# A change to a kernel

A Trainium2 kernel in raw Bass for eight cores. Each change is traced through the code before it is run; then its result is given, and at the end why.

## The inputs

The reference program's inputs, by name, type and shape, before any split over the cores:

~~~text
x: float32 [4, 2048, 512]
ctx_1024: float32 [4, 77, 512]
mask_BxSxS2_ik0: int32 [4, 2048, 77]
L0_xattn_Wq: float32 [512, 512]
L0_xattn_bq: float32 [512]
L0_xattn_Wk: float32 [512, 512]
L0_xattn_bk: float32 [512]
L0_xattn_Wv: float32 [512, 512]
L0_xattn_bv: float32 [512]
L0_xattn_Wo: float32 [512, 512]
L0_xattn_bo: float32 [512]
L0_ffn_w_fc: float32 [2048, 512]
L0_ffn_b_fc: float32 [2048]
L0_ffn_w_proj: float32 [512, 2048]
L0_ffn_b_proj: float32 [512]
~~~

## The kernel

This version passes the check below. Parts that the changes do not touch are left out, as marked.

~~~python
from contextlib import ExitStack
import concourse.bass as bass
import numpy as np
from concourse import mybir
ALU = mybir.AluOpType
ACT = mybir.ActivationFunctionType
AX = mybir.AxisListType
F32 = mybir.dt.float32
BF16 = mybir.dt.bfloat16
I16 = mybir.dt.int16
I32 = mybir.dt.int32
P = 128
E = 512
HID = 2048
B, S, S2 = 4, 2048, 77
CORES = 8
CORE_ROWS = B * S // CORES
TILES = 4
GROUPS = CORE_ROWS // (TILES * P)
ALL_TILES = GROUPS * TILES
KC = E // P
HC = HID // P
BLK = 32
WIDE = HID
HALF = WIDE // 2
TURNS = E // P
W_RING = 4
Q_RING = 3
HQT_RING = 4
HID_RING = 4
LN_EPS = 1e-5
M_BITS = 3
EXP_BITS = 0x7F800000
HALF_BIT = 0x00400000
EXP_BITS_HI = 0x7F80
HALF_BIT_HI = 0x0040
SHRINK = 2.0 ** (M_BITS - 7)
MASKED = -3.0e38
CONSTS = (-0.5, LN_EPS, -1.0, -1.0 / E / float(np.sqrt(E)), -1.0 / E)
UNSCALE = SHRINK ** -2
ATTN_SCALE = 1.0 / float(np.sqrt(np.float32(E)))
PARTS = 3
BIAS_COLS = HC + KC
FIRST = WIDE // BLK - KC
HALF_ROWS = WIDE // BLK
STREAM = (
    ("wfc", 0), ("wfc", 1), ("wfc", 2), ("wfc", 3), ("wp", 0), ("x", 0), ("wp", 1), ("x", 1), ("hid", 0), ("wp", 2),
    ("x", 2), ("wp", 3), ("hid", 1), ("x", 3), ("hid", 2), ("hid", 3), ("hid", 4), ("hid", 5), ("hid", 6),
    ("hid", 7),
)
STEP = {job: i for i, job in enumerate(STREAM)}
W_JOBS = [job for job in STREAM if job[0] in ("wfc", "wp")]
HALVED = (
    ("wfc", 0), ("wfc", 2), ("wfc", 3), ("wp", 1), ("x", 1), ("wp", 2), ("wp", 3), ("hid", 3), ("hid", 4),
    ("hid", 5), ("hid", 6),
)
DMA_TURNED = (
    ("wp", 0), ("wp", 1), ("x", 1), ("hid", 0), ("wp", 2), ("x", 2), ("wp", 3), ("hid", 1), ("x", 3), ("hid", 2),
    ("hid", 3), ("hid", 4), ("hid", 5), ("hid", 6), ("hid", 7),
)
PE_TURNED = [job for job in STREAM if job not in DMA_TURNED]
LESSENED = [job for job in DMA_TURNED if job[0] != "hid"]
SUMMED = (0, 2, 3)
MEAN_ORDER = (0, 1, 4, 5, 6, 7)
SQUARE_ORDER = (0, 1, 5, 4, 7, 6)
STATS_ORDER = (2, 3)
AGGR_ORDER = (1,)
MIDDLE = -1
TURN_ORDER = (
# ... lines 70 to 76 left out
UNIT = {unit: k for k, unit in enumerate(TURN_ORDER)}
SEEDED = (3, 4, 6, 7)
JOBS = (
# ... lines 80 to 83 left out
JOB = {job: j for j, job in enumerate(JOBS)}
JOB_BANKS = 3
WARM = 30
def halves_of(job):
    return 2 if job in HALVED else 1
def sums_through(job, half=1):
    i = STEP[job]
    return sum(halves_of(other) for other in STREAM[:i]) + min(half + 1, halves_of(job))
def unit_done(job, unit):
    return UNIT[(*job, unit)] + 1
def turned_through(job):
    return max(k for (kind, n, _), k in UNIT.items() if (kind, n) == job) + 1
def less_through(job, half=1):
    k = LESSENED.index(job)
    return sum(halves_of(other) for other in LESSENED[:k]) + min(half + 1, halves_of(job))
def turn_count(job, half=1):
    count = 0
    for other in DMA_TURNED[DMA_TURNED.index(job) % 4:DMA_TURNED.index(job) + 1:4]:
        if half == 1 or halves_of(other) == 2:
            count += 16 * (WIDE // E // halves_of(other) if other[0] == "wp" else 1)
    return count
def need(eng, semaphore, count):
    if count > 0:
        eng.wait_ge(semaphore, count)
def spread(ap, n):
    p, b = ap.shape
    return ap.rearrange("p (b o) -> p b o", o=1).broadcast_to([p, b, n])
def xattn_ffn(nc, x, mask, ctxT, WkT, WqN, WvT, WoT, bq, bk, bv, bo, w_fc, b_fc, w_proj, b_proj, out):
    with ExitStack() as ctx:
        def sb(name, shape, dt):
            return ctx.enter_context(nc.sbuf_tensor(name, shape, dt))
        def ps(name, shape, dt):
            return ctx.enter_context(nc.psum_tensor(name, shape, dt))
        def sem(name):
            return ctx.enter_context(nc.semaphore(name))
        ident = sb("ident", [P, P], F32)
        identb = sb("identb", [P, P], BF16)
        spans = sb("spans", [P, WIDE], BF16)
        consts = sb("consts", [P, len(CONSTS)], F32)
        carry = sb("carry", [P, 2], F32)
        minus_mean = sb("minus_mean", [P, 1], F32)
        wfcT = sb("wfcT", [P, KC, HID], BF16)
        wpT = sb("wpT", [P, HC, E], BF16)
        bias_rest = sb("bias_rest", [P, BIAS_COLS], F32)
        bias_part = sb("bias_part", [P, PARTS, BIAS_COLS], BF16)
        bias_rows = sb("bias_rows", [P, HID + E], BF16)
        unscale_rows = sb("unscale_rows", [P, P], BF16)
        bo_rep = sb("bo_rep", [P, E], F32)
        bk_col = sb("bk_col", [P, KC], F32)
        bv_col = sb("bv_col", [P, KC], F32)
        bq_col = sb("bq_col", [P, KC], F32)
        table = sb("table", [P, 1], F32)
        ctx_in = sb("ctx_in", [P, KC, S2], F32)
        kT = sb("kT", [P, KC, S2], F32)
        vT = sb("vT", [P, KC, S2], F32)
        keysT = sb("keysT", [P, KC, S2], F32)
        key_mean = sb("key_mean", [P, S2], F32)
        key_bias = sb("key_bias", [P, S2], F32)
        vals = sb("vals", [S2, E], F32)
        xin = [sb(f"xin{g}", [P, TILES, E], F32) for g in range(GROUPS)]
        mask_in = [sb(f"mask_in{g}", [P, TILES * S2], I32) for g in range(GROUPS)]
        mask_add = [mask_in[g][:, :].bitcast(F32).rearrange("p (t k) -> p t k", k=S2) for g in range(GROUPS)]
# ... lines 146 to 154 left out
        probsT = [sb(f"probsT{g}", [S2, TILES * P], F32) for g in range(GROUPS)]
        x1 = [sb(f"x1_{g}", [P, TILES, E], F32) for g in range(GROUPS)]
        bn2 = sb("bn2", [P, ALL_TILES, 6], F32)
        mv2 = sb("mv2", [P, ALL_TILES, 2], F32)
# ... lines 159 to 167 left out
        hid = [sb(f"hid{i}", [P, WIDE // BLK, BLK], F32) for i in range(HID_RING)]
        q_top = sb("q_top", [P, 2, WIDE // BLK], F32)
        q_mid = sb("q_mid", [P, Q_RING, 2 * HALF_ROWS], F32)
        q_pair = sb("q_pair", [P, 2, WIDE // BLK, 2], I16)
        q_val = sb("q_val", [P, Q_RING, WIDE], BF16)
        q_away = sb("q_away", [P, 2, P], BF16)
        xqT = sb("xqT", [P, ALL_TILES, KC, P], BF16)
        members = sb("members", [P, FIRST + P], BF16)
        wp_sums = sb("wp_sums", [P, E], BF16)
        hid_away = sb("hid_away", [P, HQT_RING, P], BF16)
        hqT = sb("hqT", [P, HQT_RING, HC, P], BF16)
        xT = [hid[HID_RING - GROUPS + g].rearrange("p b j -> p (b j)")[:, 0:TILES * E]
              .rearrange("p (t c r) -> p t c r", t=TILES, c=KC) for g in range(GROUPS)]
        sums_raw = bo_rep
        bfc = w_in[:, 0, :]
        squared = ctx_in.rearrange("p c k -> p (c k)").bitcast(BF16)[:, 0:E]
        wk = xT[1].rearrange("p t c r -> p (t c r)").rearrange("p (c f) -> p c f", c=KC)
        wq = x1[0].rearrange("p t e -> p (t e)").rearrange("p (c f) -> p c f", c=KC)
        wv = x1[1].rearrange("p t e -> p (t e)").rearrange("p (c f) -> p c f", c=KC)
        wo = hqT[:, 0:2, :, :].rearrange("p i c r -> p (i c r)").bitcast(F32).rearrange("p (c f) -> p c f", c=KC)
        fc_ps = [ps(f"fc_ps{i}", [P, HALF], F32) for i in range(2)]
        turn_ps = [ps(f"turn_ps{i}", [P, E], F32) for i in range(2)]
        proj_ps = ps("proj_ps", [P, E], F32)
        attn_ps = ps("attn_ps", [P, E], F32)
        av_banks = (attn_ps, proj_ps)
        proj_banks = (proj_ps, attn_ps)
        job_banks = [fc_ps[0][:, 0:E], fc_ps[0][:, E:HALF], fc_ps[1][:, 0:E]]
        warm_bank = fc_ps[1][:, E:HALF]
        ident_step, ident_ready, const_ready, mean_ready = (
            sem(n) for n in ("ident_step", "ident_ready", "const_ready", "mean_ready"))
        rows_in, bo_loaded, bias_in, bias_rep_in = (
            sem(n) for n in ("rows_in", "bo_loaded", "bias_in", "bias_rep_in"))
        ctx_loaded, wk_loaded, wq_loaded, wv_loaded, wo_loaded = (
            sem(f"{n}_loaded") for n in ("ctx", "wk", "wq", "wv", "wo"))
        w_loaded = [sem(f"w_loaded{i}") for i in range(W_RING)]
        parts_loaded = [[*(sem(f"part_loaded{n}_{r}") for r in range(WIDE // E - 1)), w_loaded[n]] for n in range(W_RING)]
        x_ahead = sem("x_ahead")
        x_loaded = [sem(f"x_loaded{g}") for g in range(GROUPS)]
        mask_loaded = [sem(f"mask_loaded{g}") for g in range(GROUPS)]
        job_done, job_out, keys_centred = (sem(n) for n in ("job_done", "job_out", "keys_centred"))
        vals_done, vals_ready = sem("vals_done"), sem("vals_ready")
        mask_step, mask_ready = [sem(f"mask_step{g}") for g in range(GROUPS)], sem("mask_ready")
        ln1_stats, ln1_mv, ln1_var, rstd1_ready = (sem(n) for n in ("ln1_stats", "ln1_mv", "ln1_var", "rstd1_ready"))
        sc_done, sc_scaled = sem("sc_done"), sem("sc_scaled")
        pt_done, probs_ready, av_done, av_out = (sem(n) for n in ("pt_done", "probs_ready", "av_done", "av_out"))
        sc_masked, sc_max, exp_done = (sem(n) for n in ("sc_masked", "sc_max", "exp_done"))
        any_key, live_step, live_ready = sem("any_key"), sem("live_step"), sem("live_ready")
        sum_live, rsum_ready, probs_scaled = sem("sum_live"), sem("rsum_ready"), sem("probs_scaled")
        rest_in, part_cut, rest_less, unscale_ready = (
            sem(n) for n in ("rest_in", "part_cut", "rest_less", "unscale_ready"))
        av_primed, av_seeded = [sem(f"av_primed{i}") for i in range(2)], sem("av_seeded")
        ln2_stats, ln2_mv, ln2_var, ln2_rstd, ln2_ready = (
            sem(n) for n in ("ln2_stats", "ln2_mv", "ln2_var", "ln2_rstd", "ln2_ready"))
        xn_done = sem("xn_done")
        q_max, q_middle, q_pairs, q_sum, q_less, spans_ready = (
            sem(n) for n in ("q_max", "q_middle", "q_pairs", "q_sum", "q_less", "spans_ready"))
        dma_turned = [[sem(f"dma_turned{i}_{half}") for half in range(2)] for i in range(4)]
        turned, turned_out = sem("turned"), sem("turned_out")
        away_zeroed, rows_zeroed = sem("away_zeroed"), sem("rows_zeroed")
        members_step, members_ready, sums_high, sums_cut, sums_ready = (
            sem(n) for n in ("members_step", "members_ready", "sums_high", "sums_cut", "sums_ready"))
# ... lines 229 to 236 left out
        wp_g = w_proj.rearrange("(r p) (u k) -> u p r k", p=P, k=E)
        def tile_of(T):
            return T // TILES, T % TILES
        def blocks_of(job):
            return (HALF if job[0] == "x" else WIDE) // BLK
        block = ctx.enter_context(nc.Block())
        @block.sync
        def _(sp):
            def load_weights(n):
                kind, u = W_JOBS[n]
                if n >= W_RING:
                    sp.wait_ge(q_sum, sums_through(W_JOBS[n - W_RING]))
                slot = w_in[:, n % W_RING, :]
                if n < len(parts_loaded):
                    for r, semaphore in enumerate(parts_loaded[n]):
                        sp.dma_start(slot[:, r * E:(r + 1) * E], wfc_g[u][:, r, :]).then_inc(semaphore, 16)
                else:
                    source = (wfc_g if kind == "wfc" else wp_g)[u]
                    sp.dma_start(slot.rearrange("p (r k) -> p r k", k=E), source).then_inc(w_loaded[n % W_RING], 16)
            def turn(job, half=None):
                kind, n = job
                i = STEP[job]
                done = dma_turned[DMA_TURNED.index(job) % 4][1 if half is None else half]
                if job in LESSENED:
                    sp.wait_ge(q_less, less_through(job, half or 0))
                else:
                    sp.wait_ge(q_sum, sums_through(job, half or 0))
                if kind == "wp":
                    for r in range(WIDE // E) if half is None else (2 * half, 2 * half + 1):
                        sp.dma_start_transpose(wpT[:, n * KC:(n + 1) * KC, r * P:(r + 1) * P],
                                               q_val[:, i % Q_RING, r * E:(r + 1) * E]).then_inc(done, 16)
                elif kind == "x":
                    tiles = slice(0, 2) if half is None else slice(half, half + 1)
                    sp.dma_start_transpose(
                        xqT[:, 2 * n + tiles.start:2 * n + tiles.stop, :, :].rearrange("p t c r -> p (t c) r"),
                        q_val[:, i % Q_RING, tiles.start * E:tiles.stop * E]).then_inc(done, 16)
                else:
                    if n < 2:
                        sp.wait_ge(vals_done, 1)
                    need(sp, proj_done, n - HQT_RING + 1)
                    c = slice(0, HC) if half is None else slice(half * HC // 2, (half + 1) * HC // 2)
                    sp.dma_start_transpose(hqT[:, n % HQT_RING, c, :], q_val[:, i % Q_RING, c.start * P:c.stop * P])\
                        .then_inc(done, 16)
            def store(T):
                g, t = tile_of(T)
                sp.wait_ge(proj_out, T + 1)
                sp.dma_start(out_g[g][:, t, :], x1[g][:, t, :]).then_inc(stored[T % 2], 16)
            def bias_to_rows(r):
                for first, n, left in ((0, HC, 0), (HC, KC, HID)):
                    sp.dma_start(bias_rows[r:r + 1, left:left + n * P].rearrange("o (p c) -> o p c", c=n),
                                 bias_part[:, r, first:first + n]).then_inc(bias_in, 16)
            load_weights(0)
            sp.dma_start(ctx_in[:, :, :], ctxT).then_inc(ctx_loaded, 16)
            sp.dma_start(wk, WkT).then_inc(wk_loaded, 16)
            for a, b in ((bk_col, bk), (bq_col, bq), (bv_col, bv)):
                sp.dma_start(a[:, :], b).then_inc(rows_in, 16)
            sp.dma_start(xin[0][:, 0:2, :], x_g[0][:, 0:2, :]).then_inc(x_ahead, 16)
            sp.dma_start(wq, WqN).then_inc(wq_loaded, 16)
            load_weights(1)
            sp.dma_start(xin[0][:, 2:TILES, :], x_g[0][:, 2:TILES, :]).then_inc(x_loaded[0], 16)
            sp.dma_start(mask_in[0][:, :], mask_g[0]).then_inc(mask_loaded[0], 16)
            sp.dma_start(wv, WvT).then_inc(wv_loaded, 16)
            load_weights(2)
            sp.dma_start(wo, WoT).then_inc(wo_loaded, 16)
            sp.dma_start(xin[1][:, :, :], x_g[1]).then_inc(x_loaded[1], 16)
            sp.dma_start(bo_rep[0:S2, :], bo.rearrange("(a n) -> a n", a=1).broadcast_to([S2, E])).then_inc(bo_loaded, 16)
            load_weights(3)
            load_weights(4)
            sp.dma_start(bias_rest[:, 0:HC], b_fc.rearrange("(p c) -> p c", c=HC)).then_inc(rest_in, 16)
            sp.dma_start(bias_rest[:, HC:BIAS_COLS], b_proj.rearrange("(p c) -> p c", c=KC)).then_inc(rest_in, 16)
            load_weights(5)
            sp.dma_start(mask_in[1][:, :], mask_g[1]).then_inc(mask_loaded[1], 16)
            for r in range(PARTS):
                sp.wait_ge(part_cut, r + 1)
                sp.wait_ge(rows_zeroed, 1)
                bias_to_rows(r)
            load_weights(6)
            load_weights(7)
            sp.wait_ge(q_sum, sums_through(W_JOBS[W_RING]))
            sp.dma_start(bfc[:, :], b_fc.rearrange("(a n) -> a n", a=1).broadcast_to([P, HID])).then_inc(bias_rep_in, 16)
            turn(("wp", 0))
            turn(("wp", 1), 0)
            turn(("wp", 1), 1)
            turn(("x", 1), 0)
            turn(("x", 1), 1)
            turn(("hid", 0))
            turn(("wp", 2), 0)
            turn(("wp", 2), 1)
            turn(("x", 2))
            turn(("wp", 3), 0)
            turn(("wp", 3), 1)
            turn(("hid", 1))
            turn(("x", 3))
            turn(("hid", 2))
            turn(("hid", 3), 0)
            store(0)
# ... lines 333 to 347 left out
            for s in stored:
                sp.wait_ge(s, 16 * (ALL_TILES // 2))
        @block.gpsimd
        def _(pool):
            def mask_bias(g):
                pool.wait_ge(mask_step[g], 1)
                pool.wait_ge(job_out, JOB["key_bias", 0] + 1)
                nc.gpsimd.tensor_tensor(
                    mask_add[g][:, :, :], mask_add[g][:, :, :],
                    key_bias[:, :].rearrange("p (o k) -> p o k", o=1).broadcast_to([P, TILES, S2]), ALU.add)\
                    .then_inc(mask_ready, 1)
            def centre_keys():
                pool.wait_ge(job_out, JOB["key_mean", 0] + 1)
                nc.gpsimd.tensor_tensor(
                    keysT[:, :, :], keysT[:, :, :],
                    key_mean[:, :].rearrange("p (o k) -> p o k", o=1).broadcast_to([P, KC, S2]), ALU.add)\
                    .then_inc(keys_centred, 1)
            def inverse_root1(g):
                r = slice(g * TILES, (g + 1) * TILES)
                pool.wait_ge(ln1_mv, (g + 1) * TILES)
                nc.gpsimd.tensor_tensor(var1[:, r], mv1[:, r, 1], consts[:, 1:2].broadcast_to([P, TILES]), ALU.add)\
                    .then_inc(ln1_var, 1)
                pool.wait_ge(ln1_var, g + 1)
                nc.gpsimd.tensor_tensor(rstd1[:, r], var1[:, r], consts[:, 0:1].broadcast_to([P, TILES]), ALU.pow)\
                    .then_inc(rstd1_ready, 1)
            def scores_masked(g):
                pool.wait_ge(sc_scaled, g + 1)
                pool.wait_ge(mask_ready, g + 1)
                nc.gpsimd.tensor_tensor(sc[g][:, :, :], sc[g][:, :, :], mask_add[g][:, :, :], ALU.add)\
                    .then_inc(sc_masked, 1)
            def sums_split(p):
                r = slice(HALF_ROWS + p * BLK, HALF_ROWS + (p + 1) * BLK)
                pool.wait_ge(turned_out, UNIT["sums", p, 0] + 1)
                nc.gpsimd.tensor_copy(wp_sums[r, :], sums_raw[r, :]).then_inc(sums_cut, 1)
                pool.wait_ge(sums_cut, p + 1)
                nc.gpsimd.tensor_tensor(wp_sums[r, :], sums_raw[r, :], wp_sums[r, :], ALU.subtract).then_inc(sums_ready, 1)
                pool.wait_ge(sums_ready, p + 1)
            def alive(g):
                r = slice(g * TILES, (g + 1) * TILES)
                pool.wait_ge(any_key, g + 1)
                nc.gpsimd.tensor_tensor(live[:, 1, r], live[:, 0, r], consts[:, 2:3].broadcast_to([P, TILES]), ALU.pow)\
                    .then_inc(live_step, 1)
                pool.wait_ge(live_step, g + 1)
                nc.gpsimd.tensor_tensor(live[:, 2, r], live[:, 1, r], live[:, 0, r], ALU.mult).then_inc(live_ready, 1)
            def minus_mean2(T):
                c = slice(T, T + 1)
                pool.wait_ge(av_out, T + 1)
                nc.gpsimd.tensor_tensor(centre2[:, c], sum2[:, c], consts[:, 3:4], ALU.mult).then_inc(mean2_ready, 1)
                nc.gpsimd.tensor_tensor(nmean2[:, c], sum2[:, c], consts[:, 4:5], ALU.mult).then_inc(nmean2_step, 1)
            def inverse_root2(n):
                r = slice(2 * n, 2 * n + 2)
                if n in SUMMED:
                    pool.wait_ge(squares_done, max(SQUARE_ORDER.index(T) for T in (2 * n, 2 * n + 1)) + 1)
                    nc.gpsimd.tensor_tensor(var2[:, r], sumsq2[:, r], consts[:, 1:2].broadcast_to([P, 2]), ALU.add)\
                        .then_inc(ln2_var, 2)
                else:
                    pool.wait_ge(ln2_mv, 2 * (AGGR_ORDER.index(n) + 1))
                    nc.gpsimd.tensor_tensor(var2[:, r], mv2[:, r, 1], consts[:, 1:2].broadcast_to([P, 2]), ALU.add)\
                        .then_inc(ln2_var, 1)
                    nc.gpsimd.tensor_tensor(nmean2[:, r], mv2[:, r, 0], consts[:, 2:3].broadcast_to([P, 2]), ALU.mult)\
                        .then_inc(ln2_var, 1)
                pool.wait_ge(ln2_var, 2 * n + 2)
                nc.gpsimd.tensor_tensor(rstd2[:, r], var2[:, r], consts[:, 0:1].broadcast_to([P, 2]), ALU.pow)\
                    .then_inc(ln2_rstd, 1)
                pool.wait_ge(ln2_rstd, n + 1)
                if n in SUMMED:
                    pool.wait_ge(nmean2_step, max(MEAN_ORDER.index(T) for T in (2 * n, 2 * n + 1)) + 1)
                nc.gpsimd.tensor_tensor(shift2[:, r], nmean2[:, r], rstd2[:, r], ALU.mult).then_inc(ln2_ready, 1)
            def cut_bias(n):
                if n == 0:
                    pool.wait_ge(rest_in, 2 * 16)
                else:
                    pool.wait_ge(rest_less, n)
                nc.gpsimd.tensor_copy(bias_part[:, n, :], bias_rest[:, :]).then_inc(part_cut, 1)
                if n + 1 < PARTS:
                    pool.wait_ge(part_cut, n + 1)
                    nc.gpsimd.tensor_tensor(bias_rest[:, :], bias_rest[:, :], bias_part[:, n, :], ALU.subtract)\
                        .then_inc(rest_less, 1)
            nc.gpsimd.memset(ident[:, :], 0.0).then_inc(ident_step, 1)
            pool.wait_ge(ident_step, 1)
            nc.gpsimd.affine_select(out=ident[:, :], in_=ident[:, :], compare_op=ALU.not_equal, fill=1.0,
                                    base=0, pattern=[[-1, P]], channel_multiplier=1).then_inc(ident_ready, 1)
            nc.gpsimd.memset(minus_mean[:, :], -1.0 / E).then_inc(mean_ready, 1)
            pool.wait_ge(const_ready, 1)
            nc.gpsimd.memset(q_away[:, :, :], 0.0).then_inc(away_zeroed, 1)
            nc.gpsimd.memset(bias_rows[:, :], 0.0).then_inc(rows_zeroed, 1)
            nc.gpsimd.memset(unscale_rows[:, :], 1.0 / UNSCALE).then_inc(unscale_ready, 1)
            nc.gpsimd.memset(members[:, :], 0.0).then_inc(members_step, 1)
            pool.wait_ge(members_step, 1)
            for i in range(2 * KC):
                a, col = i // 2, FIRST + i // 2 + i % 2 * HALF_ROWS
                need(pool, members_ready, i)
                nc.gpsimd.memset(members[a * BLK:(a + 1) * BLK, col:col + 1], 1.0).then_inc(members_ready, 1)
            pool.wait_ge(members_ready, 2 * KC)
            pool.wait_ge(unscale_ready, 1)
            centre_keys()
            mask_bias(0)
            inverse_root1(0)
            scores_masked(0)
            alive(0)
            inverse_root1(1)
            minus_mean2(0)
            for n in range(PARTS):
                cut_bias(n)
            minus_mean2(1)
            inverse_root2(0)
            mask_bias(1)
            scores_masked(1)
            inverse_root2(1)
            alive(1)
            minus_mean2(4)
            minus_mean2(5)
            inverse_root2(2)
            minus_mean2(6)
            minus_mean2(7)
            inverse_root2(3)
            sums_split(0)
            sums_split(1)
        @block.scalar
        def _(act):
            def job_away(kind, n):
                j = JOB[kind, n]
                act.wait_ge(job_done, j + 1)
                bank = job_banks[j % JOB_BANKS]
                keys = bank[:, 0:S2]
                if kind == "k":
                    o = nc.scalar.activation(kT[:, n, :], keys, ACT.Identity, bias=bk_col[:, n:n + 1])
                elif kind == "key_bias":
                    o = nc.scalar.activation(key_bias[:, :], keys, ACT.Copy, scale=ATTN_SCALE)
                elif kind == "keys":
                    o = nc.scalar.activation(keysT[:, n, :], keys, ACT.Copy, scale=ATTN_SCALE)
                elif kind == "key_mean":
                    o = nc.scalar.activation(key_mean[:, :], keys, ACT.Copy)
                elif kind == "v":
                    o = nc.scalar.activation(vT[:, n, :], keys, ACT.Identity, bias=bv_col[:, n:n + 1])
                else:
                    g, t = tile_of(n)
                    o = nc.scalar.activation(xT[g][:, t, :, :].rearrange("p c r -> p (c r)"), bank, ACT.Copy)
                o.then_inc(job_out, 1)
            def turn_away(job, unit):
                kind, n = job
                k = UNIT[kind, n, unit]
                act.wait_ge(turned, k + 1)
                if kind == "hid":
                    src = turn_ps[k % 2][:, :].bitcast(BF16).rearrange("p (c r) -> p c r", r=P)
# ... lines 493 to 501 left out
                else:
                    if n < 2:
                        act.wait_ge(vals_done, 1)
                    need(act, proj_done, n - HQT_RING + 1)
                    dst = hqT[:, n % HQT_RING, unit * HC // 2:(unit + 1) * HC // 2, :]
                nc.scalar.activation(dst, src, ACT.Copy).then_inc(turned_out, 1)
            def middle_away(job):
                kind, n = job
                k = UNIT[kind, n, MIDDLE]
                if kind == "hid":
                    need(act, proj_done, n - HQT_RING + 1)
                    act.wait_ge(turned, k + 1)
                    nc.scalar.activation(hid_away[:, n % HQT_RING, :], turn_ps[k % 2][:, 0:P], ACT.Copy, scale=-1.0)\
                        .then_inc(turned_out, 1)
                    return
                n = blocks_of(job)
                if STEP[job] == 0:
                    act.wait_ge(away_zeroed, 1)
                act.wait_ge(turned, k + 1)
                nc.scalar.activation(q_away[0:n, STEP[job] % 2, :], turn_ps[k % 2][0:n, 0:P], ACT.Copy, scale=-1.0)\
                    .then_inc(turned_out, 1)
            def sums_away(p):
                k = UNIT["sums", p, 0]
                act.wait_ge(turned, k + 1)
                act.wait_ge(vals_ready, 1)
                r = slice(p * BLK, (p + 1) * BLK)
                nc.scalar.activation(wp_sums[r, :], turn_ps[k % 2][r, :], ACT.Copy).then_inc(sums_high, 1)
                r = slice(HALF_ROWS + p * BLK, HALF_ROWS + (p + 1) * BLK)
                nc.scalar.activation(sums_raw[r, :], turn_ps[k % 2][r, :], ACT.Copy).then_inc(turned_out, 1)
            def exps(g):
                act.wait_ge(sc_max, g + 1)
                for t in range(TILES):
                    T = g * TILES + t
                    nc.scalar.activation(sc[g][:, t, :], sc[g][:, t, :], ACT.Exp, bias=nmax[:, T:T + 1],
                                         accum_out=ssum[:, T:T + 1]).then_inc(exp_done, 1)
            def probs_out(g):
                act.wait_ge(pt_done, g + 1)
                nc.scalar.activation(probsT[g][:, :], proj_ps[0:S2, :], ACT.Copy).then_inc(probs_ready, 1)
            def attn_seed(T):
                g, t = tile_of(T)
                if t < 2:
                    act.wait_ge(av_primed[t], g + 1)
                else:
                    act.wait_ge(av_out, T - 1)
                nc.scalar.activation(av_banks[t % 2][:, :], xin[g][:, t, :], ACT.Copy).then_inc(av_seeded, 1)
            def attn_out(T):
                g, t = tile_of(T)
                act.wait_ge(av_done, T + 1)
                if T // 2 in SUMMED:
                    o = nc.scalar.activation(x1[g][:, t, :], av_banks[t % 2][:, :], ACT.Copy, accum_out=sum2[:, T:T + 1])
                else:
                    o = nc.scalar.activation(x1[g][:, t, :], av_banks[t % 2][:, :], ACT.Copy)
                o.then_inc(av_out, 1)
            def squares(T):
                g, t = tile_of(T)
                act.wait_ge(mean2_ready, MEAN_ORDER.index(T) + 1)
                need(act, squares_done, SQUARE_ORDER.index(T))
                nc.scalar.activation(squared, x1[g][:, t, :], ACT.Square, bias=centre2[:, T:T + 1],
                                     scale=1.0 / float(np.sqrt(E)), accum_out=sumsq2[:, T:T + 1]).then_inc(squares_done, 1)
            def proj_seed(T):
                g, t = tile_of(T)
                if T < 2:
                    act.wait_ge(av_out, ALL_TILES)
                else:
                    act.wait_ge(proj_out, T - 1)
                nc.scalar.activation(proj_banks[T % 2][:, :], x1[g][:, t, :], ACT.Copy, scale=1.0 / UNSCALE)\
                    .then_inc(proj_seeded, 1)
            def normalize(T):
                g, t = tile_of(T)
                n = T // 2
                act.wait_ge(ln2_ready, n + 1)
                if n >= 2:
                    act.wait_ge(q_sum, sums_through(("x", n - 2)))
                blocks = slice(T % 2 * (E // BLK), (T % 2 + 1) * (E // BLK))
                nc.scalar.activation(xn[n % 2][:, blocks, :],
                                     x1[g][:, t, :].rearrange("p (b j) -> p b j", j=BLK), ACT.Identity,
                                     bias=shift2[:, T:T + 1], scale=rstd2[:, T:T + 1]).then_inc(xn_done, 1)
            def seed(T, u):
                act.wait_ge(staged, 2 * (T - 1) + u + 1)
                nc.scalar.activation(fc_ps[u][:, :], bfc[:, u * HALF:(u + 1) * HALF], ACT.Copy, scale=1.0 / UNSCALE)\
                    .then_inc(seeded, 1)
            def gelu(T, u):
                if T >= HID_RING:
                    act.wait_ge(q_sum, sums_through(("hid", T - HID_RING)))
                elif T >= HID_RING - GROUPS:
                    act.wait_ge(sc_done, (T - (HID_RING - GROUPS) + 1) * TILES)
                blocks = HALF // BLK
                act.wait_ge(fc_done, 2 * T + u + 1)
                nc.scalar.activation(hid[T % HID_RING][:, u * blocks:(u + 1) * blocks, :],
                                     fc_ps[u][:, :].rearrange("p (b j) -> p b j", j=BLK), ACT.Gelu, scale=UNSCALE)\
                    .then_inc(staged, 1)
            def projected(T):
                g, t = tile_of(T)
                act.wait_ge(proj_done, T + 1)
                nc.scalar.activation(x1[g][:, t, :], proj_banks[T % 2][:, :], ACT.Copy, scale=UNSCALE).then_inc(proj_out, 1)
            act.wait_ge(const_ready, 1)
            nc.scalar.activation(table[:, :], consts[:, 0:1], ACT.Exp)
            nc.scalar.activation(spans[:, :].rearrange("b (o j) -> b o j", j=BLK), spread(ident[:, 0:WIDE // BLK], BLK),
# ... lines 600 to 604 left out
            turn_away(("wfc", 0), 3)
            act.wait_ge(rows_in, 3 * 16)
            job_away("k", 0)
            job_away("k", 1)
# ... lines 609 to 679 left out
            gelu(2, 0)
            act.wait_ge(bias_rep_in, 16)
            seed(3, 0)
            attn_out(6)
# ... lines 684 to 733 left out
        def _(pe):
            def turn_middle(job):
                kind, n = job
                i, blocks = STEP[job], blocks_of(job)
                k = UNIT[kind, n, MIDDLE]
                pe.wait_ge(q_middle, i + 1)
                need(pe, turned_out, k - 1)
                if kind == "hid":
                    blocks = 2 * blocks
                upper = q_mid[:, i % Q_RING, 0:blocks].bitcast(BF16).rearrange("p (b h) -> p b h", h=2)[:, :, 1]
                nc.tensor.matmul(turn_ps[k % 2][0:blocks, 0:P], upper, identb[:, :], start=True, stop=True)\
                    .then_inc(turned, 1)
            def turn(job, unit):
                kind, n = job
                i = STEP[job]
                k = UNIT[kind, n, unit]
                if kind == "hid":
                    pe.wait_ge(q_sum, sums_through(job, unit * halves_of(job) // 2))
                    need(pe, turned_out, k - 1)
                    bank = turn_ps[k % 2][:, :].bitcast(BF16)
                    for j in range(HC // 2):
                        col = unit * HALF + j * P
                        mm = nc.tensor.transpose(bank[:, j * P:(j + 1) * P], q_val[:, i % Q_RING, col:col + P],
                                                 identb[:, :])
                    mm.then_inc(turned, 1)
                    return
                pe.wait_ge(q_sum, sums_through(job, unit * halves_of(job) // ((HALF if kind == "x" else WIDE) // E)))
                pe.wait_ge(turned_out, max(unit_done(job, MIDDLE), k - 1))
                if i == 0:
                    pe.wait_ge(spans_ready, 1)
                for j in range(TURNS):
                    col = unit * E + j * P
                    nc.tensor.matmul(turn_ps[k % 2][:, j * P:(j + 1) * P], q_val[:, i % Q_RING, col:col + P],
                                     identb[:, :], start=(j == 0), stop=False, skip_group_check=True)
                for j in range(TURNS):
                    col = unit * E + j * P
                    mm = nc.tensor.matmul(turn_ps[k % 2][:, j * P:(j + 1) * P], spans[:, col:col + P],
                                          q_away[:, i % 2, :], start=False, stop=(j == TURNS - 1), skip_group_check=True)
                mm.then_inc(turned, 1)
            def sums_of_wp(p):
                k = UNIT["sums", p, 0]
                pe.wait_ge(members_ready, 2 * KC)
                for n in (2 * p, 2 * p + 1):
                    wait_turned(("wp", n), WIDE // E - 1)
                need(pe, turned_out, k - 1)
                for i in range(2 * KC):
                    c = 2 * KC * p + i
                    rows = members[:, FIRST - KC * c:FIRST - KC * c + P]
                    mm = nc.tensor.matmul(turn_ps[k % 2][:, :], rows, wpT[:, c, :], start=(i == 0), stop=(i == 2 * KC - 1))
                mm.then_inc(turned, 1)
            def job(kind, n):
# ... lines 785 to 792 left out
                else:
                    for c in range(KC):
# ... lines 795 to 798 left out
                        elif kind == "keys":
                            left, right = wq[:, c, n * P:(n + 1) * P], kT[:, c, :]
                        elif kind == "key_mean":
                            left, right = minus_mean[:, :].broadcast_to([P, P]), keysT[:, c, :]
                        else:
                            left, right = wv[:, c, n * P:(n + 1) * P], ctx_in[:, c, :]
                        mm = nc.tensor.matmul(bank[:, 0:S2], left, right, start=(c == 0), stop=(c == KC - 1))
                mm.then_inc(job_done, 1)
            def values():
                pe.wait_ge(wo_loaded, 16)
                pe.wait_ge(job_out, JOB["v", KC - 1] + 1)
                for c in range(KC):
                    mm = nc.tensor.matmul(proj_ps[0:S2, :], vT[:, c, :], wo[:, c, :], start=(c == 0), stop=(c == KC - 1))
                mm.then_inc(vals_done, 1)
            def scores(T):
                g, t = tile_of(T)
                if g > 0:
                    pe.wait_ge(av_out, g * TILES - 1)
                pe.wait_ge(job_out, JOB["xT", T] + 1)
                pe.wait_ge(keys_centred, 1)
                for c in range(KC):
                    mm = nc.tensor.matmul(attn_ps[:, t * S2:(t + 1) * S2], xT[g][:, t, c, :], keysT[:, c, :],
                                          start=(c == 0), stop=(c == KC - 1))
                mm.then_inc(sc_done, 1)
            def probs_turned(g):
                if g == 0:
                    pe.wait_ge(vals_ready, 1)
                else:
                    pe.wait_ge(av_out, g * TILES)
                pe.wait_ge(probs_scaled, g + 1)
                for t in range(TILES):
                    mm = nc.tensor.transpose(proj_ps[0:S2, t * P:(t + 1) * P], sc[g][:, t, :], ident[:, :])
                mm.then_inc(pt_done, 1)
            def ready_bank(i, g):
                if i == 0:
                    pe.wait_ge(sc_scaled, g + 1)
                else:
                    pe.wait_ge(probs_ready, g + 1)
                nc.tensor.matmul(av_banks[i][:, :], identb[:, :],
                                 identb[:, :].rearrange("p (o n) -> p o n", o=1).broadcast_to([P, E // P, P]),
                                 start=True, stop=True).then_inc(av_primed[i], 1)
            def attend(T):
                g, t = tile_of(T)
                pe.wait_ge(probs_ready, g + 1)
                pe.wait_ge(av_seeded, T + 1)
                nc.tensor.matmul(av_banks[t % 2][:, :], probsT[g][:, t * P:(t + 1) * P], vals[:, :],
                                 start=False, stop=True, skip_group_check=True).then_inc(av_done, 1)
            def warm(products):
                for _ in range(products):
                    nc.tensor.matmul(warm_bank, identb[:, :],
                                     identb[:, :].rearrange("p (o n) -> p o n", o=1).broadcast_to([P, E // P, P]),
                                     start=True, stop=True)
            def wait_turned(job, unit):
                if job in PE_TURNED:
                    pe.wait_ge(turned_out, unit_done(job, unit // 2 if job[0] == "hid" else unit))
                else:
                    half = unit * 2 // (HALF // E if job[0] == "x" else WIDE // E) if job in HALVED else 1
                    for part in range(2 - halves_of(job), half + 1):
                        pe.wait_ge(dma_turned[DMA_TURNED.index(job) % 4][part], turn_count(job, part))
            def fc(T, u):
                if u == 0:
                    wait_turned(("x", T // 2), T % 2)
                if T == 0:
                    pe.wait_ge(bias_in, 2 * PARTS * 16)
                    pe.wait_ge(unscale_ready, 1)
                    pe.wait_ge(job_out, len(JOBS))
                    pe.wait_ge(turned_out, unit_done(("wfc", 2 * u + 1), WIDE // E - 1))
                elif T in SEEDED:
                    pe.wait_ge(seeded, 2 * SEEDED.index(T) + u + 1)
                else:
                    pe.wait_ge(staged, 2 * (T - 1) + u + 1)
                for j in range(HALF // E):
                    cols = slice(u * HALF + j * E, u * HALF + (j + 1) * E)
                    bank = fc_ps[u][:, j * E:(j + 1) * E]
                    if T not in SEEDED:
                        nc.tensor.matmul(bank, unscale_rows[:, :], bias_rows[:, cols], start=True, stop=False)
                    for c in range(KC):
                        mm = nc.tensor.matmul(bank, xqT[:, T, c, :], wfcT[:, c, cols], start=False, stop=(c == KC - 1),
                                              skip_group_check=T in SEEDED)
                mm.then_inc(fc_done, 1)
            def proj(T, u):
                bank = proj_banks[T % 2]
                if u == 0:
                    pe.wait_ge(proj_seeded, T + 1)
                    nc.tensor.matmul(bank[:, :], unscale_rows[:, :], bias_rows[:, HID:HID + E], start=False,
                                     stop=False, skip_group_check=True)
                if T < 2:
                    wait_turned(("wp", u), WIDE // E - 1)
                wait_turned(("hid", T), u)
                for c in range(u * KC, (u + 1) * KC):
                    mm = nc.tensor.matmul(bank[:, :], hqT[:, T % HQT_RING, c, :], wpT[:, c, :],
                                          start=False, stop=False, skip_group_check=True)
                if u == HC // KC - 1:
                    pe.wait_ge(turned_out, unit_done(("hid", T), MIDDLE))
                    pe.wait_ge(sums_high, 2)
                    pe.wait_ge(sums_ready, 2)
                    mm = nc.tensor.matmul(bank[:, :], hid_away[:, T % HQT_RING, :], wp_sums[:, :], start=False, stop=True,
                                          skip_group_check=True)
                if u == HC // KC - 1:
                    mm.then_inc(proj_done, 1)
            pe.wait_ge(const_ready, 1)
# ... lines 900 to 914 left out
            pe.wait_ge(job_out, max(JOB["k", m] for m in range(KC)) + 1)
            pe.wait_ge(rows_in, 3 * 16)
            job("key_bias", 0)
            pe.wait_ge(wq_loaded, 16)
# ... lines 919 to 1041 left out
        def _(dve):
            def source(job):
                kind, n = job
                if kind == "x":
                    return xn[n % 2]
                return hid[n % HID_RING]
            def block_max_part(job, r):
                w = W_JOBS.index(job)
                dve.wait_ge(parts_loaded[w][r], 16)
                reduced = nc.vector.tensor_reduce(
                    q_top[:, STEP[job] % 2, r * (E // BLK):(r + 1) * (E // BLK)],
                    w_in[:, w, r * E:(r + 1) * E].rearrange("p (b j) -> p b j", j=BLK), AX.X,
                    ALU.max, apply_absolute_value=True)
                if r == WIDE // E - 1:
                    reduced.then_inc(q_max, 1)
            def block_max(job):
# ... lines 1058 to 1063 left out
                elif kind == "x":
                    dve.wait_ge(xn_done, 2 * n + 2)
                    src = source(job)[:, :, :]
                else:
# ... lines 1068 to 1070 left out
                nc.vector.tensor_reduce(q_top[:, i % 2, 0:blocks_of(job)], src, AX.X, ALU.max,
                                        apply_absolute_value=True).then_inc(q_max, 1)
            def block_middle(job):
                i, n = STEP[job], blocks_of(job)
# ... lines 1075 to 1104 left out
            def block_pairs(job):
                i, n = STEP[job], blocks_of(job)
                dve.wait_ge(q_middle, i + 1)
                upper = q_mid[:, i % Q_RING, 0:n].bitcast(I16).rearrange("p (b h) -> p b h", h=2)[:, :, 1:2]
                k = LESSENED.index(job)
                need(dve, q_less, less_through(LESSENED[k - 2]) if k >= 2 else 0)
                nc.vector.tensor_scalar(q_pair[:, k % 2, 0:n, :], upper.broadcast_to([P, n, 2]),
                                        EXP_BITS_HI, HALF_BIT_HI, ALU.bitwise_and, ALU.bitwise_or).then_inc(q_pairs, 1)
            def block_less(job, half=None):
                i, n = STEP[job], blocks_of(job)
                k = LESSENED.index(job)
                b = slice(0, n) if half is None else slice(half * n // 2, (half + 1) * n // 2)
                dve.wait_ge(q_sum, sums_through(job, half or 0))
                dve.wait_ge(q_pairs, k + 1)
                shape = "p (b j w) -> p b j w"
                pair = q_pair[:, k % 2, b, :].bitcast(BF16).rearrange("p b (o w) -> p b o w", o=1)\
                    .broadcast_to([P, b.stop - b.start, BLK // 2, 2])
                values = q_val[:, i % Q_RING, b.start * BLK:b.stop * BLK].rearrange(shape, j=BLK // 2, w=2)
                nc.vector.tensor_tensor(values, values, pair, ALU.subtract).then_inc(q_less, 1)
            def mask_term(g):
                dve.wait_ge(mask_loaded[g], 16)
                nc.vector.tensor_scalar(mask_add[g].rearrange("p t k -> p (t k)"), mask_in[g][:, :],
                                        0.0, MASKED, ALU.is_equal, ALU.mult).then_inc(mask_step[g], 1)
            def ln1_bn(T):
                g, t = tile_of(T)
                dve.wait_ge(x_ahead if T < 2 else x_loaded[g], 16)
                nc.vector.bn_stats(bn1[:, T, :], xin[g][:, t, :]).then_inc(ln1_stats, 1)
            def ln1_aggr(g):
                dve.wait_ge(ln1_stats, (g + 1) * TILES)
                nc.vector.memset(carry[:, 0:1], 0.0)
                for T in range(g * TILES, (g + 1) * TILES):
                    nc.vector.bn_aggr(mv1[:, T, :], bn1[:, T, :]).then_inc(ln1_mv, 1)
            def scores_out(g):
                dve.wait_ge(sc_done, (g + 1) * TILES)
                dve.wait_ge(rstd1_ready, g + 1)
                nc.vector.tensor_tensor(sc[g][:, :, :], attn_ps[:, 0:TILES * S2].rearrange("p (t k) -> p t k", k=S2),
                                        spread(rstd1[:, g * TILES:(g + 1) * TILES], S2), ALU.mult).then_inc(sc_scaled, 1)
            def scores_max(g):
                r = slice(g * TILES, (g + 1) * TILES)
                dve.wait_ge(sc_masked, g + 1)
                nc.vector.tensor_reduce(nmax[:, r], sc[g][:, :, :], AX.X, ALU.max, negate=True).then_inc(sc_max, 1)
            def scores_live(g):
                r = slice(g * TILES, (g + 1) * TILES)
                dve.wait_ge(sc_max, g + 1)
                nc.vector.tensor_scalar(live[:, 0, r], nmax[:, r], -0.5 * MASKED, None, ALU.is_le).then_inc(any_key, 1)
            def probs_live(g):
                r = slice(g * TILES, (g + 1) * TILES)
                dve.wait_ge(exp_done, (g + 1) * TILES)
                dve.wait_ge(live_ready, g + 1)
                nc.vector.tensor_tensor(ssum[:, r], ssum[:, r], live[:, 2, r], ALU.mult).then_inc(sum_live, 1)
            def probs_rsum(g):
                r = slice(g * TILES, (g + 1) * TILES)
                dve.wait_ge(sum_live, g + 1)
                nc.vector.reciprocal(rsum[:, r], ssum[:, r]).then_inc(rsum_ready, 1)
            def probs_scale(g):
                dve.wait_ge(rsum_ready, g + 1)
                nc.vector.tensor_tensor(sc[g][:, :, :], sc[g][:, :, :],
                                        spread(rsum[:, g * TILES:(g + 1) * TILES], S2), ALU.mult).then_inc(probs_scaled, 1)
            def values_out():
                dve.wait_ge(vals_done, 1)
                dve.wait_ge(bo_loaded, 16)
                nc.vector.tensor_tensor(vals[:, :], proj_ps[0:S2, :], bo_rep[0:S2, :], ALU.add).then_inc(vals_ready, 1)
            def ln2(T):
                g, t = tile_of(T)
                dve.wait_ge(av_out, T + 1)
                nc.vector.bn_stats(bn2[:, T, :], x1[g][:, t, :]).then_inc(ln2_stats, 1)
            def ln2_aggr(n):
                dve.wait_ge(ln2_stats, max(STATS_ORDER.index(T) for T in (2 * n, 2 * n + 1)) + 1)
                nc.vector.memset(carry[:, 1:2], 0.0)
                for T in (2 * n, 2 * n + 1):
                    nc.vector.bn_aggr(mv2[:, T, :], bn2[:, T, :]).then_inc(ln2_mv, 1)
# ... lines 1176 to 1299 left out
def kernel(x, ctx_1024, mask_BxSxS2_ik0, L0_xattn_Wq, L0_xattn_bq, L0_xattn_Wk, L0_xattn_bk, L0_xattn_Wv,
# ... lines 1301 to 1303 left out
    def chunked(w):
        return np.ascontiguousarray(w.reshape(-1, P, w.shape[-1]).transpose(1, 0, 2))
# ... lines 1306 to 1324 left out
    for core in range(CORES):
# ... lines 1326 to 1333 left out
    laid = {name[3:]: nc.dram_tensor(name, a.shape, mybir.dt.from_np(a.dtype), kind="ExternalInput").ap()
            for name, a in in_maps[0].items()}
    out = nc.dram_tensor("out_0", (CORE_ROWS, E), F32, kind="ExternalOutput").ap()
# ... lines 1337 to 1340 left out
~~~

## The check

Each version is built for the chip and then run in the instruction-level simulator with its race detector on. The run must end, and the outputs must be finite and agree with the reference within bounds. A version can fail by a data race, a semaphore race, a deadlock, NaN or inf, wrong values, a read of memory that it has not written, or a refusal by the build. The simulator fills memory that was never written with NaN and refuses most reads of bytes that still belong to an earlier tile.

## Change 1, to the kernel above

~~~diff
--- before.py
+++ after.py
@@ -40,7 +40,6 @@
 UNSCALE = SHRINK ** -2
 ATTN_SCALE = 1.0 / float(np.sqrt(np.float32(E)))
 PARTS = 3
-BIAS_COLS = HC + KC
 FIRST = WIDE // BLK - KC
 HALF_ROWS = WIDE // BLK
 STREAM = (
@@ -124,9 +123,9 @@
         minus_mean = sb("minus_mean", [P, 1], F32)
         wfcT = sb("wfcT", [P, KC, HID], BF16)
         wpT = sb("wpT", [P, HC, E], BF16)
-        bias_rest = sb("bias_rest", [P, BIAS_COLS], F32)
-        bias_part = sb("bias_part", [P, PARTS, BIAS_COLS], BF16)
-        bias_rows = sb("bias_rows", [P, HID + E], BF16)
+        bias_rest = sb("bias_rest", [P, HC], F32)
+        bias_part = sb("bias_part", [P, PARTS, HC], BF16)
+        bias_rows = sb("bias_rows", [P, HID], BF16)
         unscale_rows = sb("unscale_rows", [P, P], BF16)
         bo_rep = sb("bo_rep", [P, E], F32)
         bk_col = sb("bk_col", [P, KC], F32)
@@ -180,6 +179,7 @@
               .rearrange("p (t c r) -> p t c r", t=TILES, c=KC) for g in range(GROUPS)]
         sums_raw = bo_rep
         bfc = w_in[:, 0, :]
+        bproj_rep = xin[0][:, 0, :]
         squared = ctx_in.rearrange("p c k -> p (c k)").bitcast(BF16)[:, 0:E]
         wk = xT[1].rearrange("p t c r -> p (t c r)").rearrange("p (c f) -> p c f", c=KC)
         wq = x1[0].rearrange("p t e -> p (t e)").rearrange("p (c f) -> p c f", c=KC)
@@ -195,8 +195,8 @@
         warm_bank = fc_ps[1][:, E:HALF]
         ident_step, ident_ready, const_ready, mean_ready = (
             sem(n) for n in ("ident_step", "ident_ready", "const_ready", "mean_ready"))
-        rows_in, bo_loaded, bias_in, bias_rep_in = (
-            sem(n) for n in ("rows_in", "bo_loaded", "bias_in", "bias_rep_in"))
+        rows_in, bo_loaded, bias_in, bias_rep_in, bproj_in, bias_added = (
+            sem(n) for n in ("rows_in", "bo_loaded", "bias_in", "bias_rep_in", "bproj_in", "bias_added"))
         ctx_loaded, wk_loaded, wq_loaded, wv_loaded, wo_loaded = (
             sem(f"{n}_loaded") for n in ("ctx", "wk", "wq", "wv", "wo"))
         w_loaded = [sem(f"w_loaded{i}") for i in range(W_RING)]
@@ -282,9 +282,8 @@
                 sp.wait_ge(proj_out, T + 1)
                 sp.dma_start(out_g[g][:, t, :], x1[g][:, t, :]).then_inc(stored[T % 2], 16)
             def bias_to_rows(r):
-                for first, n, left in ((0, HC, 0), (HC, KC, HID)):
-                    sp.dma_start(bias_rows[r:r + 1, left:left + n * P].rearrange("o (p c) -> o p c", c=n),
-                                 bias_part[:, r, first:first + n]).then_inc(bias_in, 16)
+                sp.dma_start(bias_rows[r:r + 1, :].rearrange("o (p c) -> o p c", c=HC), bias_part[:, r, :])\
+                    .then_inc(bias_in, 16)
             load_weights(0)
             sp.dma_start(ctx_in[:, :, :], ctxT).then_inc(ctx_loaded, 16)
             sp.dma_start(wk, WkT).then_inc(wk_loaded, 16)
@@ -302,8 +301,7 @@
             sp.dma_start(bo_rep[0:S2, :], bo.rearrange("(a n) -> a n", a=1).broadcast_to([S2, E])).then_inc(bo_loaded, 16)
             load_weights(3)
             load_weights(4)
-            sp.dma_start(bias_rest[:, 0:HC], b_fc.rearrange("(p c) -> p c", c=HC)).then_inc(rest_in, 16)
-            sp.dma_start(bias_rest[:, HC:BIAS_COLS], b_proj.rearrange("(p c) -> p c", c=KC)).then_inc(rest_in, 16)
+            sp.dma_start(bias_rest[:, :], b_fc.rearrange("(p c) -> p c", c=HC)).then_inc(rest_in, 16)
             load_weights(5)
             sp.dma_start(mask_in[1][:, :], mask_g[1]).then_inc(mask_loaded[1], 16)
             for r in range(PARTS):
@@ -314,6 +312,8 @@
             load_weights(7)
             sp.wait_ge(q_sum, sums_through(W_JOBS[W_RING]))
             sp.dma_start(bfc[:, :], b_fc.rearrange("(a n) -> a n", a=1).broadcast_to([P, HID])).then_inc(bias_rep_in, 16)
+            sp.wait_ge(av_seeded, 1)
+            sp.dma_start(bproj_rep[:, :], b_proj.rearrange("(a n) -> a n", a=1).broadcast_to([P, E])).then_inc(bproj_in, 16)
             turn(("wp", 0))
             turn(("wp", 1), 0)
             turn(("wp", 1), 1)
@@ -413,9 +413,16 @@
                 if n in SUMMED:
                     pool.wait_ge(nmean2_step, max(MEAN_ORDER.index(T) for T in (2 * n, 2 * n + 1)) + 1)
                 nc.gpsimd.tensor_tensor(shift2[:, r], nmean2[:, r], rstd2[:, r], ALU.mult).then_inc(ln2_ready, 1)
+            def bias_to_residual(T):
+                g, t = tile_of(T)
+                pool.wait_ge(xn_done, T + 1)
+                if T == 0:
+                    pool.wait_ge(bproj_in, 16)
+                nc.gpsimd.tensor_tensor(x1[g][:, t, :], x1[g][:, t, :], bproj_rep[:, :], ALU.add).then_inc(bias_added, 1)
+                pool.wait_ge(bias_added, T + 1)
             def cut_bias(n):
                 if n == 0:
-                    pool.wait_ge(rest_in, 2 * 16)
+                    pool.wait_ge(rest_in, 16)
                 else:
                     pool.wait_ge(rest_less, n)
                 nc.gpsimd.tensor_copy(bias_part[:, n, :], bias_rest[:, :]).then_inc(part_cut, 1)
@@ -455,14 +462,22 @@
             scores_masked(1)
             inverse_root2(1)
             alive(1)
+            bias_to_residual(0)
+            bias_to_residual(1)
+            bias_to_residual(2)
             minus_mean2(4)
             minus_mean2(5)
             inverse_root2(2)
+            bias_to_residual(3)
             minus_mean2(6)
             minus_mean2(7)
             inverse_root2(3)
             sums_split(0)
+            bias_to_residual(4)
+            bias_to_residual(5)
             sums_split(1)
+            bias_to_residual(6)
+            bias_to_residual(7)
         @block.scalar
         def _(act):
             def job_away(kind, n):
@@ -564,6 +579,7 @@
                     act.wait_ge(av_out, ALL_TILES)
                 else:
                     act.wait_ge(proj_out, T - 1)
+                act.wait_ge(bias_added, T + 1)
                 nc.scalar.activation(proj_banks[T % 2][:, :], x1[g][:, t, :], ACT.Copy, scale=1.0 / UNSCALE)\
                     .then_inc(proj_seeded, 1)
             def normalize(T):
@@ -859,7 +875,7 @@
                 if u == 0:
                     wait_turned(("x", T // 2), T % 2)
                 if T == 0:
-                    pe.wait_ge(bias_in, 2 * PARTS * 16)
+                    pe.wait_ge(bias_in, PARTS * 16)
                     pe.wait_ge(unscale_ready, 1)
                     pe.wait_ge(job_out, len(JOBS))
                     pe.wait_ge(turned_out, unit_done(("wfc", 2 * u + 1), WIDE // E - 1))
@@ -880,8 +896,6 @@
                 bank = proj_banks[T % 2]
                 if u == 0:
                     pe.wait_ge(proj_seeded, T + 1)
-                    nc.tensor.matmul(bank[:, :], unscale_rows[:, :], bias_rows[:, HID:HID + E], start=False,
-                                     stop=False, skip_group_check=True)
                 if T < 2:
                     wait_turned(("wp", u), WIDE // E - 1)
                 wait_turned(("hid", T), u)
~~~

### Trace

1. The diff, hunk by hunk.
   - `BIAS_COLS` goes; `bias_rest` becomes [128,16] F32, `bias_part` [128,3,16] BF16 and `bias_rows` [128,2048] BF16.
   - `bproj_rep = xin[0][:, 0, :]`, an alias of [128,512] F32. New semaphores `bproj_in` and `bias_added`.
   - `bias_to_rows` issues one DMA instead of two; `rest_in` gets one DMA instead of two.
   - SP: `wait_ge(av_seeded, 1)`, then a broadcast DMA of `b_proj` into `bproj_rep`, placed before `turn(("wp", 0))`.
   - Pool: `bias_to_residual(T)` adds `bproj_rep` to `x1[g][:, t, :]`; eight calls are placed among the later Pool work. `cut_bias(0)` waits for 16.
   - ACT: `proj_seed` also waits `bias_added >= T + 1`.
   - PE: `fc(0)` waits `bias_in >= 48`; `proj` loses its bias matmul.

2. Counts and shapes. `bias_in` gets 3 DMAs x 16 = 48, and the wait is `PARTS * 16` = 48. `rest_in` gets one DMA, and the wait is 16. Both wait for the whole total, so DMAs in flight together cannot meet them early. `b_fc` as `(p c)` with c=16 is [128,16], equal to `bias_rest`. A row of 2048 splits into 128 x 16 against `bias_part[:, r, :]`. SBUF use shrinks. Closed.

3. Is anything still reading the dropped columns? `bias_rows[:, HID:HID + E]` occurred only in the matmul that is removed; `fc` reads `cols` up to 2048. Rows 0 to 2 are filled by DMA, and the rest are zero from `memset`, waited through `rows_zeroed` before the DMAs. Closed among the printed lines.

4. Who still needs the old bytes of `xin[0][:, 0, :]` when the DMA overwrites them? The readers are `ln1_bn(0)` on DVE, the xT job for tile 0 on PE, and `attn_seed(0)` on ACT. `attn_seed(0)` waits `av_primed[0] >= 1`, raised by `ready_bank(0, 0)`, which waits `sc_scaled >= 1`. That comes from `scores_out(0)`, which waits `sc_done >= 4` and `rstd1_ready >= 1`. `scores(0)` waits `job_out` past xT of tile 0, and `rstd1_ready` stands behind `ln1_mv >= 4` and `ln1_stats >= 4`. So all three readers have finished at `av_seeded = 1`, provided that the first seed is tile 0; `attend(T)` waiting `av_seeded >= T + 1` uses that numbering. The earlier load of those bytes was awaited through `x_ahead`. The second load of `xin[0]` writes tiles 2 and 3, which are other bytes. Tiles 1 to 3 are not overwritten. Closed.

5. Can the new SP wait close a cycle? Every input and weight load, up to `load_weights(7)` and `bfc`, stands before it. Behind it are turns and stores. The first thing that needs a turn is the reuse of `q_val`: step 4 (`wp` 0) uses slot 4 % 3 = 1, reused by step 7 (`x` 1). Step 5 is `x` 0, whose maximum waits `xn_done >= 2`, hence `normalize(1)`, `ln2_ready`, `av_out >= 2` and so `av_seeded`. With DVE summing in stream order, step 7 comes after `av_seeded = 1` in any case. The other users of turned weights, `proj` and `sums_of_wp`, come later still. Scores of group 0 need only inputs loaded earlier. No cycle appears.

6. The new Pool operand. Both inputs and the output are F32 in SBUF, [128,512] each, with no PSUM. The Trainium skill, on the GPSIMD engine, says that consecutive Pool instructions are no barrier between its cores; each add is followed by `pool.wait_ge(bias_added, T + 1)`, and it keeps the same partitions.

7. Does the add change `x1` under another reader? Readers of the pre-bias `x1` are `squares`, `ln2` and `normalize`. `normalize(T)` waits `ln2_ready`, behind `squares_done` or `ln2_mv`; those were awaited by Pool in `inverse_root2`. For T=4, `inverse_root2(2)` waits max(3, 2) + 1 = 4 squares, covering 5 and 4. For T=2, `bn_stats` of 2 and 3 stand behind `ln2_mv >= 2`. `normalize(T)` itself is covered by `xn_done >= T + 1` if ACT normalizes in tile order. The ACT program lines that would show the order are left out; within a pair, the printed consumer only asks for both. This stays an open risk, with no line against it.

8. Reads after the add. `proj_seed(T)` waits `bias_added >= T + 1`, and `projected(T)` writes `x1` after `proj_done`, which follows `proj_seeded`. The store follows `proj_out`. So the add cannot land late.

9. Pool order, first trips. `bias_to_residual(0)` and `(1)` need `xn_done` 1 and 2 and `bproj_in`; SP gets there by step 5. `bias_to_residual(2)` needs `normalize(2)`, which needs `inverse_root2(1)`, earlier on Pool. Question: must ACT pass `squares(5)` or `squares(4)`, which need `minus_mean2(4)` and `(5)` behind this add, before `normalize(2)`? `x` 1 is step 7, while `x` 2 is step 10; `normalize(2)` uses `xn[1]` for the first time and needs none of group 1's squares. The exact ACT order is among the left-out lines, so this is not proved, but nothing printed forces the cycle.

10. Middle trips. `bias_to_residual(3)` stands before `minus_mean2(6)`, which feeds `squares(7)` and `(6)`. `gelu(2, 0)` waits on `fc(2)`, which needs `x` 1 turned, hence `xn_done >= 4`; `attn_out(6)` is issued after `gelu(2, 0)`. So `normalize(3)` comes before `attn_out(6)` and before those squares. No cycle there. `inverse_root2(2)`, which precedes the add, needs squares 5 and 4 only, and they do not wait for tile 3's addition.

11. Last trips. `sums_split(1)` now follows `xn_done >= 6`. The second sums need `wp` 3 (step 11), which DVE sums after `x` 2 (step 10), which itself needs `xn_done >= 6`; nothing is inverted. `bias_to_residual(6)` and `(7)` follow `sums_split(1)`. `proj_seed(6)` waits `proj_out >= 5`, so `proj(4)` with `hid` 4 (step 16), after `x` 3 (step 13), after `xn_done >= 8`. `proj_seed(2)` waits `proj_out >= 1`, and `proj(0)` needs `sums_ready >= 2`, so Pool has by then passed the additions up to 5. `proj_seed(0)` needs only `bias_added` 1, early on Pool.

12. Does the removed matmul carry state? It had `start=False` and neither set up the bank nor incremented anything. The `wait_ge(proj_seeded, T + 1)` stays. `ready_bank` in group 1 writes the whole of both banks with `start=True`, setting the written bits over all columns and partitions, and `attend` keeps them. The Trainium skill, on PSUM, says that ACT writes leave the bits alone and a matmul without the first flag adds where they are set. So the `hqT` products add onto the seed.

13. Values. Seed: (x1 + b) / 256; `projected` scales by 256. The sum x1 + b + projection equals the former one, with b now in F32 rather than in three BF16 parts. The bias joins after the second norm has read `x1`, so the norm is unaffected.

14. Weighing. No fault is certain. The riskiest new access is the Pool add onto `x1`, closed against `normalize` by `pool.wait_ge(xn_done, T + 1)`, and against the seed by `act.wait_ge(bias_added, T + 1)`. What remains is the unseen ACT order: a deadlock at `bias_to_residual(2)` or a race if tiles are normalized out of order. The split placement of the additions for tiles 2 and 3 fits an ACT order that avoids the first. The forecast is a pass.

Verdict before the run: it passes the check (chance of passing: 83 in 100).

### Result

The version passed the check. It also gave the right result on a Trainium2 chip.

## Why change 1 passed

A near version failed with a data race:

~~~text
RaceCondition: Serialization hazard (Pool instruction with Q7 core 6 reading SBUF partitions 96-111 then Pool instruction with Q7 core 0 reading SBUF partitions 96-111): the earlier instruction is Pool instruction #71 and engine Pool is only synchronized with Pool instructions through #69 when the current instruction issues; two Q7 cores both reading, or both writing, the same 16 SBUF partitions at the same time can corrupt data and hang the Pool engine (seen on trn2 hardware). Make the Pool engine wait for the earlier instruction's completion before it issues the current one.
Earlier instruction:
[cut]
~~~

From that version to this one:

~~~diff
--- before.py
+++ after.py
@@ -420,4 +420,5 @@
                     pool.wait_ge(bproj_in, 16)
                 nc.gpsimd.tensor_tensor(x1[g][:, t, :], x1[g][:, t, :], bproj_rep[:, :], ALU.add).then_inc(bias_added, 1)
+                pool.wait_ge(bias_added, T + 1)
             def cut_bias(n):
                 if n == 0:
~~~

The weakest place is the new `tensor_tensor` in `bias_to_residual` beside `sums_split`. Its operands start at partition 0, so Q7 core 6 reads 96-111. `sums_split(1)` uses `slice(HALF_ROWS + p * BLK, ...)`, which is 96 to 128, and cores count from that start, so core 0 reads 96-111. The message gives the deciding rule: two Q7 cores reading the same 16 partitions at once can corrupt data and hang Pool. The Trainium skill's GPSIMD page adds that consecutive Pool instructions are no barrier between cores.

The versions differ only in `pool.wait_ge(bias_added, T + 1)`. Without it, the additions for tiles 4 and 5 run unwaited into the `tensor_copy` of `sums_split(1)`. The message fits: Pool is synchronized through #69, two instructions short of #71. The message as printed names neither instruction, but the Pool program does: the wait on `sums_ready` reaches the subtract of `sums_split(0)`, and only the additions for tiles 4 and 5 stand between it and `sums_split(1)`, the only Pool reads that start at partition 96. So #69 is that subtract and #71 the addition for tile 5. `sums_split(1)`'s wait on `turned_out` does not cover that addition.

Before the change, `sums_split(1)` directly followed `sums_split(0)`, whose closing `pool.wait_ge(sums_ready, p + 1)` protected it.

The trace in hindsight. Step 6 decided it: it named the missing core barrier and quoted the wait that matters. Its "it keeps the same partitions" is false beside `sums_split(1)`, whose operands start at 96, so core 0 instead of core 6 serves 96-111. Step 11 says `proj_seed(0)` "needs only `bias_added` 1"; it also waits `av_out` for 8. Step 14 ranked the Pool add onto `x1` as riskiest, but only against `normalize` and the seed, and missed the core overlap.

Steps 5, 7, 9 and 10 rest partly on left-out ACT or DVE order, and step 4 on the left-out xT product. The pass shows that the build's actual order held in the simulator and the chip result was right, so the deadlock and race doubts of steps 7 and 9 did not come true.

To carry over. When a Pool instruction is inserted beside another whose operand starts at a different partition, recount which Q7 core serves each 16 partitions and check that Pool waits for the earlier one to complete.
